# A change to a kernel

A Trainium2 kernel in raw Bass. Each change is traced through the code before it is run; then its result is given, and at the end why.

## The inputs

From the reference program:

~~~python
kernel_name = 'mk_seq_preln_d1_jaxref_r8_9bf31f'
~~~

The reference program's inputs, by name, type and shape:

~~~text
L0_attn_hidden_states: float32 [8, 512, 128]
L0_attn_Wq: float32 [128, 512]
L0_attn_Wk: float32 [128, 512]
L0_attn_Wv: float32 [128, 512]
L0_attn_Wbeta: float32 [128, 64]
L0_attn_Wtg: float32 [128, 64]
L0_attn_mode_logits: float32 [8, 8]
L0_attn_log_decay: float32 [8, 8]
L0_attn_omega_log_scale: float32 [8, 8]
L0_attn_Wg: float32 [128, 512]
L0_attn_Wo: float32 [512, 128]
L0_ffn_gate_w: float32 [8, 128]
L0_ffn_w13_weight: float32 [8, 512, 128]
L0_ffn_w2_weight: float32 [8, 128, 256]
~~~

## The kernel

This version passes the check below. Parts that the changes do not touch are left out, as marked.

~~~python
from contextlib import ExitStack
import concourse.bass as bass
from concourse import mybir
F32 = mybir.dt.float32
ALU = mybir.AluOpType
ACT = mybir.ActivationFunctionType
AX_X = mybir.AxisListType.X
B, T, D = 8, 512, 128
H, DK, DV, M = 8, 64, 64, 8
HALF = DK // 2
C = 32
NC = T // C
SPAN = 64
SUPER = T // SPAN
NSEQ = H * B
NT = T // 128
PAIRS = M // 2
# ... lines 18 to 20 left out
HM = H * M
E_X, GROUPS, INTER = 8, 4, 256
# ... lines 23 to 48 left out
def program(nc, x, Wq, Wk, Wv, Wbeta, Wtg, mode_logits, log_decay, omega_log, Wg, Wo, gate_w, w13, w2,
            c_mat, c_pos, c_col, c_small, out):
    def dram(name, shape):
        return nc.dram_tensor(name, shape, F32, kind="Internal").ap()
    KQ_s = dram("KQ_s", (H, B, 128, NT, 2 * WIN))
    V_s = dram("V_s", (H, B, SPAN, SUPER, DV))
    G_s = dram("G_s", (H, B, 2, M, T))
    EG_s = dram("EG_s", (H, B, M, T))
    COL_s = dram("COL_s", (H, B, 128, 3, PAIRS, SUPER))
# ... lines 58 to 60 left out
    with ExitStack() as whole:
# ... lines 62 to 68 left out
        ident = keep("ident", [128, 128])
        prepare(nc, sems, fresh, x, Wq, Wk, Wv, Wbeta, Wtg, mode_logits, log_decay, omega_log,
                c_mat, c_pos, c_col, ident, XN_s, KQ_s, V_s, G_s, EG_s, COL_s, TAB_s)
        recurrence(nc, sems, fresh, c_mat, ident, KQ_s, V_s, G_s, EG_s, COL_s, TAB_s, O_s)
        experts(nc, sems, fresh, x, Wg, Wo, gate_w, w13, w2, c_small, ident, XN_s, O_s, out)
def prepare(nc, sems, fresh, x, Wq, Wk, Wv, Wbeta, Wtg, mode_logits, log_decay, omega_log,
            c_mat, c_pos, c_col, ident, XN_s, KQ_s, V_s, G_s, EG_s, COL_s, TAB_s):
    with ExitStack() as ctx:
# ... lines 77 to 87 left out
        with nc.Block() as block:
            @block.sync
            def _(sp):
                sp.dma_start(ident[:, :], c_mat[0]).then_inc(loaded, 16)
# ... lines 92 to 127 left out
        project(nc, sems, fresh, x, wq, wk, wv, wbt, rho, tri, ones_c, ident, XN_s, raw, KQ_s, V_s, G_s, EG_s)
        with ExitStack() as part:
            cols = part.enter_context(nc.sbuf_tensor("cols", [128, NSEQ, 3, PAIRS, SUPER], F32))
            with nc.Block() as block:
# ... lines 132 to 144 left out
                def _(act):
                    move(act.copy, exp_out, 1)
# ... lines 147 to 158 left out
def project(nc, sems, fresh, x, wq, wk, wv, wbt, rho, tri, ones_c, ident, XN_s, raw, KQ_s, V_s, G_s, EG_s):
    with ExitStack() as ctx:
# ... lines 161 to 177 left out
        ex = sb("ex", [128, NT, HM])
        gt, gt2, egt = sb("gt", [HM, T]), sb("gt2", [HM, T]), sb("egt", [HM, T])
        bank = [ps(f"bank{i}", [128, 512]) for i in range(8)]
        (loaded, dve_s, act_s, pool_s, std_in, std_out, xn_done, xt_done, xt_copied, proj, freed_q, freed_k,
         freed_v, freed_z, logs_in, logs_out, g_done, sums, exp_in, exp_out, gt_done, scaled, put, k_done) = sems[:24]
        DVE_BEFORE, DVE_TILE = 7, 2
        with nc.Fori(0, B) as b:
            with nc.Block() as block:
# ... lines 186 to 209 left out
                def _(pe):
                    pe.wait_ge(xn_done, 1)
                    for i in range(NT):
                        last = pe.transpose(bank[0][:, 128 * i:128 * i + 128], xs[:, i, :], ident[:, :])
                    last.then_inc(xt_done, 1)
# ... lines 215 to 239 left out
                def _(act):
# ... lines 241 to 243 left out
                    act.wait_ge(xt_done, 1)
                    act.copy(xT[:, :], bank[0][:, :]).then_inc(xt_copied, 1)
                    for i in range(NT):
# ... lines 247 to 250 left out
                        act.copy(qk[:, 0, i, :], bank[o][:, :]).then_inc(freed_q, 1)
                        act.activation(sqq[:, 0, :], bank[o][:, :], ACT.Square).then_inc(freed_q, 1)
                        act.copy(qk[:, 1, i, :], bank[o + 1][:, :])\
                           .then_inc(act_s, 1)
                        act.activation(sqq[:, 1, :], bank[o + 1][:, :], ACT.Square).then_inc(freed_k, 1)
                        act.copy(vv[:, i, :, :], bank[o + 2][:, :].rearrange("p (h d) -> p h d", h=H)).then_inc(freed_v, 1)
# ... lines 257 to 264 left out
                    act.copy(gt[:, :], bank[2][0:HM, :]).then_inc(gt_done, 1)
                    act.wait_ge(gt_done, 1)
                    act.activation(egt[:, :], gt[:, :], ACT.Exp).then_inc(gt_done, 1)
                    act.copy(gt2[:, :].rearrange("m (c d i) -> m c d i", d=2, i=C),
                             bcast(gt[:, :].rearrange("m (c d i) -> m c d i", d=2, i=C)[:, :, 1, :], 2, 2)).then_inc(gt_done, 1)
                    act.wait_ge(exp_in, 1)
                    act.activation(ex[:, :, :], raw[:, 1, bass.ds(b * NT, NT), :], ACT.Exp).then_inc(exp_out, 1)
# ... lines 272 to 275 left out
                def _(dve):
# ... lines 277 to 331 left out
                    v.link(dve.tensor_scalar(raw[:, 1, here, :], ex[:, :, :], -1.0, None, ALU.mult))
# ... lines 333 to 403 left out
def recurrence(nc, sems, fresh, c_mat, ident, KQ_s, V_s, G_s, EG_s, COL_s, TAB_s, O_s):
    GROUP = SUPER // 2
    with ExitStack() as ctx:
# ... lines 407 to 411 left out
        Qd = sb("Qd", [128, 2, PAIRS, T])
        KD = sb("KD", [128, 2, PAIRS, SUPER, DK])
        SC = sb("SC", [128, 3, PAIRS, SUPER, SPAN])
        DB = sb("DB", [128, PAIRS, SUPER, SPAN])
        XO, TM = sb("XO", [128, PAIRS, SUPER, C]), sb("TM", [128, PAIRS, SUPER, C])
        XN, ZM = sb("XN", [128, PAIRS, SUPER, SPAN]), sb("ZM", [128, PAIRS, SUPER, SPAN])
        V = sb("V", [128, 2, SUPER, DV])
        col = sb("col", [128, 2, 3, PAIRS, SUPER])
        decay = sb("decay", [128, 2, PAIRS, SUPER])
# ... lines 421 to 425 left out
        AL, XL, EL = sb("AL", [128, C, C]), sb("XL", [128, C, C]), sb("EL", [128, C * C // 4])
        below = sb("below", [128, SPAN])
        S = sb("S", [128, 2, PAIRS, DV])
        Sdec = sb("Sdec", [128, PAIRS, DV])
        R, W = sb("R", [128, PAIRS, DV]), sb("W", [128, PAIRS, DV])
# ... lines 431 to 436 left out
        (l_win, l_gr, l_eg, l_col, l_v, l_tab, pe_t, act_t, rot_k, rot_q, pe_s, d_ready, d_exp, scored,
         dve_s, qd_done, xt_done, pe_kd, kd_done, pe_m, act_m, pe_r, act_r, pe_w, act_w, pe_f, act_f,
         s_dec, pe_o, act_o, stored, l_const) = sems[:32]
        with nc.Block() as block:
            @block.sync
            def _(sp):
                sp.dma_start(below[:, :], c_mat[3, :, 0:SPAN]).then_inc(l_const, 16)
                sp.wait_ge(l_const, 16)
            @block.vector
            def _(dve):
# ... lines 447 to 449 left out
                for e in range(2):
                    rows = slice(64 * e + C, 64 * e + SPAN)
                    dve.tensor_copy(ZM[rows, :, :, C:], bcast(bcast(ident[rows, rows], 1, SUPER), 1, PAIRS)).then_inc(dve_s, 1)
                dve.wait_ge(dve_s, 8)
        fresh()
        RUNS, WRITES = SUPER, SUPER - 1
        def emit(n0, h0, odd, steps, first=False):
            sets = 1 if first else 0
            def here(eng, sem, dmas, k):
                if k or first:
                    eng.wait_ge(sem, 16 * dmas * (k + 1 if first else k))
            def parts(k):
                return (odd + k) % 2, (odd + k + 1) % 2
            def keys_and_queries(par):
                return slice(0, 3, 2) if par == 0 else slice(1, 3)
            def both_scores(par):
                return slice(0, 2) if par == 0 else slice(0, 3, 2)
            with nc.Block() as block:
                @block.sync
                def _(sp):
                    def load_win(n):
                        sp.dma_start(win[:, :, :], KQ_s.rearrange("h b p i e -> (h b) p i e")[bass.ds(n, 1)].rearrange("a p i e -> p (a i) e")).then_inc(l_win, 16)
                    def load_eg(n, slot):
                        for e in range(2):
                            sp.dma_start(EG[64 * e:64 * e + 64, slot],
                                         EG_s.rearrange("h b m t -> (h b) m t")[bass.ds(n, 1), e::2, :].broadcast_to([64, PAIRS, T])).then_inc(l_eg, 16)
                    def load_g(n):
                        for e in range(2):
                            for u in range(2):
                                at = 64 * e + C * u
                                sp.dma_start(DB[at:at + C].rearrange("p a c i -> p a (c i)"),
                                             G_s.rearrange("h b u m t -> (h b) u m t")[bass.ds(n, 1), u, e::2, :].broadcast_to([C, PAIRS, T])).then_inc(l_gr, 16)
                    def load_tab(h, ks):
                        for k in ks:
                            sp.dma_start(tab[:, k], TAB_s[bass.ds(h, 1), k].rearrange("a p b t -> (a p) b t")).then_inc(l_tab, 16)
                    if first:
                        load_win(n0 + 1)
                        load_tab(h0, range(4))
                        load_g(n0 + 1)
                        load_eg(n0 + 1, (odd + 1) % 2)
                    ran = prepared = loads = 0
                    for k, (runs, prepares, more) in enumerate(steps):
                        now, par = parts(k)
                        if prepares:
                            if k:
                                sp.wait_ge(pe_o, RUNS * k)
                            n = n0 + (k + 1)
                            sp.dma_start(col[:, par], COL_s.rearrange("h b p k a c -> (h b) p k a c")[bass.ds(n, 1)].rearrange("a p k b c -> (a p) k b c")).then_inc(l_col, 16)
                            for e in range(2):
                                sp.dma_start(V[64 * e:64 * e + 64, par],
                                             V_s.rearrange("h b t c e -> (h b) t c e")[bass.ds(n, 1)].rearrange("a t c e -> (a t) c e")).then_inc(l_v, 16)
                            prepared += 1
                        if more:
# ... lines 503 to 516 stand in the diff
                            loads += 1
                        if runs:
                            sp.wait_ge(act_o, k + 1)
                            sp.dma_start(O_s[bass.ds(n0 + k, 1)].rearrange("a (i p) v -> p (a i) v", p=128), O[:, k % 2]).then_inc(stored, 16)
                            ran += 1
                    if ran:
                        sp.wait_ge(stored, 16 * ran)
                    for sem, dmas in ((l_win, 1), (l_gr, 4), (l_eg, 2)):
                        if loads + sets:
                            sp.wait_ge(sem, 16 * dmas * (loads + sets))
                    if prepared:
                        sp.wait_ge(l_v, 32 * prepared)
                        sp.wait_ge(l_col, 16 * prepared)
                    if first or any(more and k == 6 for k, (_, _, more) in enumerate(steps)):
                        sp.wait_ge(l_tab, 64)
                @block.scalar
                def _(act):
                    token_rows = PR[0][:, :].rearrange("p (z a f) -> p z a f", z=2, a=PAIRS)
                    for k, (runs, prepares, more) in enumerate(steps):
# ... lines 536 to 546 stand in the diff
                        def first_block(e):
                            rows = slice(64 * e, 64 * e + C)
                            act.copy(XN[rows, :, :, 0:C], XO[rows, :, :, :]).then_inc(act_m, 1)
                        def transposed(sets, r):
                            act.wait_ge(pe_t, 4 * sets + r + 1)
                            if r == 0 and (k or runs or sets):
                                act.wait_ge(rot_k, NT * (k + 1))
                                act.wait_ge(rot_q, NT * (k + 1))
                            act.copy(kqT[:, r, :], PR[1][:, :]).then_inc(act_t, 1)
                        def exponential(c):
                            if c == 0:
                                act.wait_ge(d_ready, k + 1)
                                act.wait_ge(l_col, 16 * (k + 1))
                            for p in range(PAIRS):
                                last = act.activation(DB[:, p, c, :], DB[:, p, c, :], ACT.Exp, bias=col[:, par, 0, p, c:c + 1])
                            last.then_inc(d_exp, 1)
                        def token_keys(c):
                            if c % 2 == 0:
                                act.wait_ge(pe_kd, GROUP * k + c // 2 + 1)
                            for p in range(PAIRS):
                                last = act.activation(KD[:, par, p, c, :], token_rows[:, c % 2, p, :], ACT.Copy,
                                                      scale=col[:, par, 2, p, c:c + 1])
                            last.then_inc(kd_done, 1)
                        if first and k == 0:
                            for r in range(4):
# ... lines 572 to 592 stand in the diff
                        else:
                            plan = ACT_PLACES if prepares else [1] + [0] * (2 * SUPER - 1)
                            for c in range(SUPER):
                                if c:
                                    act.wait_ge(pe_r, WRITES * k + c)
                                    if c == 1 and k:
                                        act.wait_ge(l_col, 16 * k)
                                        act.wait_ge(qd_done, 5 * k)
                                    for p in range(PAIRS):
                                        last = act.activation(R[:, p, :], KS[:, 0, p, :], ACT.Copy, scale=col[:, now, 1, p, c:c + 1])
                                    last.then_inc(act_r, 1)
                                    if c < WRITES:
                                        for p in range(PAIRS):
                                            last = act.activation(Sdec[:, p, :], S[:, c % 2, p, :], ACT.Copy, scale=decay[:, now, p, c:c + 1])
                                        last.then_inc(s_dec, 1)
# ... lines 608 to 620 stand in the diff
                            act.copy(O[:, k % 2], OB[:, :, :]).then_inc(act_o, 1)
                            for job in jobs:
                                job()
                @block.vector
                def _(dve):
                    v = Chain(dve, dve_s)
                    for k, (runs, prepares, _) in enumerate(steps):
                        now, par = parts(k)
                        if not prepares:
                            continue
                        def only_below():
                            here(dve, l_gr, 4, k)
                            every = DB[:, :, :, :].rearrange("p a c i -> p (a c) i")
                            dve.tensor_tensor(every, every, bcast(below[:, :], 1, PAIRS * SUPER), ALU.add).then_inc(d_ready, 1)
                        def products(query, i):
                            t = slice(128 * i, 128 * i + 128)
                            plane = 2 if query else par
                            if i == 0:
                                if first or k == 7:
                                    dve.wait_ge(l_tab, 64)
                                if k + sets:
                                    dve.wait_ge(act_t, 4 * (k + sets))
                                if k:
                                    dve.wait_ge(pe_o, RUNS * k)
                                    dve.wait_ge(qd_done, 5 * k)
                                    dve.wait_ge(scored, SUPER * k)
                            at = 2 if query else 0
                            v(dve.tensor_tensor(tmpv[:, query], tab[:, at, :, t], bcast(kqT[:, at, t], 1, PAIRS), ALU.mult))
                            v(dve.tensor_tensor(KP[:, plane, :, t], tab[:, at + 1, :, t], bcast(kqT[:, at + 1, t], 1, PAIRS), ALU.mult))
                            marks[query] = v.n
                        def total(query, i):
                            t = slice(128 * i, 128 * i + 128)
                            plane = 2 if query else par
                            v.wait(marks[query])
                            dve.tensor_tensor(KP[:, plane, :, t], KP[:, plane, :, t], tmpv[:, query], ALU.add).then_inc(rot_q if query else rot_k, 1)
                        def rotate(i):
                            if i:
                                dve.wait_ge(rot_k, NT * k + i)
                            products(0, i)
                            if i:
                                dve.wait_ge(rot_q, NT * k + i)
                            products(1, i)
                            total(0, i)
                            total(1, i)
                        marks = [0, 0]
                        def decayed_q():
                            here(dve, l_eg, 2, k)
                            dve.tensor_copy(decay[:, par], EG[:, par, :, SPAN - 1::SPAN]).then_inc(qd_done, 1)
                            dve.wait_ge(rot_q, NT * (k + 1))
                            for i in range(NT):
                                t = slice(128 * i, 128 * i + 128)
                                dve.tensor_tensor(Qd[:, par, :, t], EG[:, par, :, t], KP[:, 2, :, t], ALU.mult).then_inc(qd_done, 1)
                        def take_scores(c):
                            dve.wait_ge(pe_s, SUPER * k + c + 1)
                            dve.wait_ge(d_exp, SUPER * k + c + 1)
                            dve.tensor_tensor(SC[:, both_scores(par), :, c, :],
                                              SP[c % 3][:, :].rearrange("p (a z i) -> p z a i", a=PAIRS, z=2),
                                              bcast(DB[:, :, c, :], 1, 2), ALU.mult).then_inc(scored, 1)
                        def to_lanes():
                            dve.wait_ge(scored, SUPER * (k + 1))
                            v(dve.transpose(AL[:, :, :], SC[:, 0, :, :, 0:C].rearrange("p a c i -> p i (a c)")))
                            v.link(dve.memset(XL[:, :, :], 0.0))
                            v.link(dve.memset(XL[:, :, :].rearrange("p i j -> p (i j)")[:, ::C + 1], 1.0))
                        def eliminate(r):
                            rows, done = C - 1 - r, r + 1
                            e = EL[:, 0:rows * done].rearrange("p (i j) -> p i j", i=rows)
                            v.link(dve.tensor_tensor(e, bcast(AL[:, r + 1:, r], 2, done), bcast(XL[:, r, 0:done], 1, rows), ALU.mult))
# ... lines 688 to 696 stand in the diff
                        rotate(2)
                        take_scores(0)
                        take_scores(1)
                        rotate(3)
                        take_scores(2)
                        take_scores(3)
                        decayed_q()
                        for c in range(4, SUPER):
                            take_scores(c)
                        to_lanes()
                        for r in range(C - 1):
                            eliminate(r)
                        from_lanes()
                @block.tensor
                def _(pe):
                    wins = turned = 0
                    token_rows = PR[0][:, :].rearrange("p (z a f) -> p z a f", z=2, a=PAIRS)
                    for k, (runs, prepares, more) in enumerate(steps):
                        now, par = parts(k)
                        def transposes(sets, r):
                            if r == 0:
# ... lines 718 to 724 stand in the diff
                                pe.wait_ge(act_t, 4 * sets + r)
                            off = WIN * (r // 2) + HALF * (r % 2)
                            for i in range(NT):
                                for e in range(2):
                                    last = pe.matmul(PR[1][64 * e:64 * e + 64, 128 * i:128 * i + 128], win[:, i, off:off + DK],
                                                     ident[:, :], start=True, stop=True)
# ... lines 731 to 745 stand in the diff
                                    for e in range(2):
# ... lines 747 to 754 stand in the diff
                            last.then_inc(pe_m, 1)
                        def scores(c):
                            i = c // 2
                            pe.wait_ge(rot_k, NT * k + i + 1)
                            pe.wait_ge(rot_q, NT * k + i + 1)
                            if c >= 3:
                                pe.wait_ge(scored, SUPER * k + c - 2)
                            elif k:
                                pe.wait_ge(scored, SUPER * k)
                            kq, t0, t1 = keys_and_queries(par), SPAN * c, SPAN * c + C
                            out = SP[c % 3][:, :].rearrange("p (a g i) -> p a g i", a=PAIRS, i=C)
                            for p in range(PAIRS):
                                for e in range(2):
                                    f = slice(64 * e, 64 * e + 64)
                                    pe.matmul(out[64 * e:64 * e + C, p].rearrange("p (z u) i -> p z (u i)", z=2), KP[f, par, p, t0:t1],
                                              KP[f, kq, p, t0:t0 + SPAN], start=True, stop=True)
                                for e in range(2):
                                    f = slice(64 * e, 64 * e + 64)
                                    last = pe.matmul(out[64 * e + C:64 * e + SPAN, p, 0::3, :], KP[f, par, p, t1:t1 + C],
                                                     KP[f, kq, p, t1:t1 + C], start=True, stop=True)
                            last.then_inc(pe_s, 1)
                        def token_keys(c2):
                            pe.wait_ge(rot_k, NT * k + c2 + 1)
# ... lines 778 to 784 stand in the diff
                                    for e in range(2):
                                        f = slice(64 * e, 64 * e + 64)
                                        last = pe.matmul(token_rows[f, z, p, :], KP[f, par, p, t0:t0 + SPAN], ident[f, f], start=True, stop=True)
                            last.then_inc(pe_kd, 1)
                        def read_state(c):
                            pe.wait_ge(act_f, WRITES * k + c)
                            for p in range(PAIRS):
                                for e in range(2):
                                    f = slice(64 * e, 64 * e + 64)
                                    last = pe.matmul(KS[f, 0, p, :], KP[f, now, p, SPAN * c:SPAN * c + SPAN], S[f, c % 2, p, :], start=True, stop=True)
                            last.then_inc(pe_r, 1)
                        def solve_values(c):
# ... lines 797 to 803 stand in the diff
                                    last = pe.matmul(WP[f, 0, p, :], XN[f, p, c, :], V[f, now, c, :], start=(p == 0), stop=(c == 0 and p == PAIRS - 1))
                            if c == 0:
                                last.then_inc(pe_w, 1)
                        def solve_reads(c):
                            pe.wait_ge(act_r, WRITES * k + c)
                            for p in range(PAIRS):
                                for e in range(2):
                                    f = slice(64 * e, 64 * e + 64)
                                    last = pe.matmul(WP[f, 0, p, :], XN[f, p, c, :], R[f, p, :], start=False, stop=(p == PAIRS - 1))
                            last.then_inc(pe_w, 1)
                        def keep_state(c):
                            pe.wait_ge(s_dec, (WRITES - 1) * k + c)
                            pe.matmul(KS[:, 1].rearrange("p a v -> p (a v)"), ident[:, :], Sdec[:, :, :].rearrange("p a v -> p (a v)"),
                                      start=True, stop=False)
                        def write_state(c):
                            if c == 0 and k:
                                pe.wait_ge(kd_done, SUPER * k)
                            for p in range(PAIRS):
                                for e in range(2):
                                    f = slice(64 * e, 64 * e + 64)
                                    last = pe.matmul(KS[f, 1, p, :], KD[f, now, p, c, :], W[f, p, :], start=(c == 0 and p == 0), stop=(p == PAIRS - 1))
# ... lines 825 to 861 stand in the diff
                        else:
# ... lines 863 to 889 stand in the diff
        emit(NSEQ - B, H - 1, 0, [(True, True, k < B - 2) for k in range(B - 1)] + [(True, False, False)])
def experts(nc, sems, fresh, x, Wg, Wo, gate_w, w13, w2, c_small, ident, XN_s, O_s, out):
    KT = H * DV // 128
    IC = 2 * INTER // 128
    with ExitStack() as ctx:
        def sb(name, shape):
            return ctx.enter_context(nc.sbuf_tensor("moe_" + name, shape, F32))
        def ps(name, shape):
            return ctx.enter_context(nc.psum_tensor("moe_" + name, shape, F32))
        wg, wo = sb("wg", [128, H * DV]), sb("wo", [128, KT, D])
        gw, gwT = sb("gw", [E_X, D]), sb("gwT", [D, E_X])
        w13T = sb("w13T", [D, E_X, IC, 128])
        w2T = sb("w2T", [128, E_X, INTER // 128, D])
        earlier = sb("earlier", [128, E_X, E_X])
        earlier_g = sb("earlier_g", [128, GROUPS, GROUPS])
        bank = [ps(f"ebank{i}", [128, 512]) for i in range(8)]
        sm = sems
        with ExitStack() as part:
            nat13 = part.enter_context(nc.sbuf_tensor("nat13", [128, E_X, IC, D], F32))
            nat2 = part.enter_context(nc.sbuf_tensor("nat2", [D, E_X, INTER], F32))
            loaded, turned, copied = sm[:3]
            with nc.Block() as block:
                @block.sync
                def _(sp):
                    sp.dma_start(wg[:, :], Wg).then_inc(loaded, 16)
                    sp.dma_start(wo[:, :, :], Wo.rearrange("(k p) n -> p k n", p=128)).then_inc(loaded, 16)
                    sp.dma_start(gw[:, :], gate_w).then_inc(loaded, 16)
                    sp.dma_start(nat13[:, :, :, :], w13.rearrange("e (i p) d -> p e i d", p=128)).then_inc(loaded, 16)
                    sp.dma_start(nat2[:, :, :], w2.rearrange("e d i -> d e i")).then_inc(loaded, 16)
                    sp.dma_start(earlier[:, :, :].rearrange("p a b -> p (a b)"),
                                 c_small[1:2, 0:64].broadcast_to([128, 64])).then_inc(loaded, 16)
                    sp.dma_start(earlier_g[:, :, :].rearrange("p a b -> p (a b)"),
                                 c_small[1:2, 64:80].broadcast_to([128, 16])).then_inc(loaded, 16)
                    sp.wait_ge(loaded, 7 * 16)
                @block.tensor
                def _(pe):
                    pe.wait_ge(loaded, 7 * 16)
                    pe.transpose(bank[0][:, 0:E_X], gw[:, :], ident[0:E_X, 0:E_X]).then_inc(turned, 1)
                    for e in range(E_X):
                        if e:
                            pe.wait_ge(copied, 1 + 2 * e)
                        for i in range(IC):
                            last = pe.transpose(bank[1][:, 128 * i:128 * i + 128], nat13[:, e, i, :], ident[:, :])
                        last.then_inc(turned, 1)
                        for i in range(INTER // 128):
                            last = pe.transpose(bank[2][:, 128 * i:128 * i + 128], nat2[:, e, 128 * i:128 * i + 128], ident[:, :])
                        last.then_inc(turned, 1)
                @block.vector
                def _(dve):
                    dve.wait_ge(turned, 1)
                    dve.tensor_copy(gwT[:, :], bank[0][:, 0:E_X]).then_inc(copied, 1)
                    for e in range(E_X):
# ... lines 942 to 956 left out
        sc = sb("sc", [128, NT, E_X])
# ... lines 958 to 968 left out
        with nc.Fori(0, B) as b:
            with nc.Block() as block:
# ... lines 971 to 981 left out
                def _(pe):
# ... lines 983 to 985 left out
                    for k in range(KT):
                        for i in range(NT):
                            pe.wait_ge(gated, i + 1)
                            last = pe.transpose(bank[4 + k][:, 128 * i:128 * i + 128], o[:, i, 128 * k:128 * k + 128], ident[:, :])
# ... lines 990 to 997 left out
                    for i in range(NT):
                        last = pe.transpose(bank[1][:, 128 * i:128 * i + 128], xn[:, i, :], ident[:, :])
# ... lines 1000 to 1027 left out
                def _(act):
# ... lines 1029 to 1031 left out
                    for k in range(KT):
                        act.wait_ge(pe_to, k + 1)
                        act.copy(oT[:, k, :], bank[4 + k][:, :]).then_inc(oT_s, 1)
# ... lines 1035 to 1037 left out
                    act.copy(x2T[:, :], bank[1][:, :]).then_inc(x2_s, 1)
                    act.wait_ge(e_in, 1)
                    act.activation(sc[:, :, :], sc[:, :, :], ACT.Exp).then_inc(e_out, 1)
# ... lines 1041 to 1047 left out
                def _(dve):
# ... lines 1049 to 1069 left out
                    dve.tensor_tensor(sc[:, :, :], raw, bcast(red[:, :], 2, E_X), ALU.subtract).then_inc(e_in, 1)
                    dve.wait_ge(e_out, 1)
                    v.link(dve.tensor_reduce(red[:, :], sc[:, :, :], AX_X, ALU.add))
                    v.link(dve.reciprocal(red[:, :], red[:, :]))
                    v.link(dve.tensor_tensor(sc[:, :, :], sc[:, :, :], bcast(red[:, :], 2, E_X), ALU.mult))
                    per = E_X // GROUPS
                    v.link(dve.tensor_tensor(grp[:, :, :], sc[:, :, 0::per], sc[:, :, 1::per], ALU.max))
                    def ranks(values, n, to, one, two, first_wins):
                        for i in range(NT):
                            other = bcast(values[:, i, :], 1, n)
                            own = bcast(values[:, i, :], 2, n)
                            v(dve.tensor_tensor(one[:, i], other, own, ALU.is_equal))
                            v(dve.tensor_tensor(two[:, i], other, own, ALU.is_gt))
                        v.wait()
                        for i in range(NT):
                            v(dve.tensor_tensor(one[:, i], one[:, i], first_wins[:, :, :], ALU.mult))
                        v.wait()
                        v.link(dve.tensor_tensor(one[:, :, :, :], one[:, :, :, :], two[:, :, :, :], ALU.add))
                        v.link(dve.tensor_reduce(to[:, :, :], one[:, :, :, :], AX_X, ALU.add))
                    ranks(grp, GROUPS, rank_g, cg, cg2, earlier_g)
                    v.link(dve.tensor_scalar(rank_g[:, :, :], rank_g[:, :, :], 2.0, None, ALU.is_lt))
                    for j in range(per):
                        v(dve.tensor_tensor(sc[:, :, j::per], sc[:, :, j::per], rank_g[:, :, :], ALU.mult))
                    v.wait()
                    ranks(sc, E_X, rank, ce, ce2, earlier)
                    v.link(dve.tensor_scalar(rank[:, :, :], rank[:, :, :], 2.0, None, ALU.is_lt))
                    v.link(dve.tensor_tensor(comb[:, :, :], sc[:, :, :], rank[:, :, :], ALU.mult))
# ... lines 1097 to 1122 left out
def _constants(np):
    f = np.float32
    at = np.arange(128)
    same = (at[:, None] // SPAN) == (at[None, :] // SPAN)
# ... lines 1127 to 1132 left out
    mat[3, :, C:2 * C] = np.where((at % SPAN >= C)[:, None], below, 0.0)
# ... lines 1134 to 1142 left out
def kernel(**inputs):
# ... lines 1144 to 1149 left out
    for name, a in {**given, **_constants(_np)}.items():
        arrays[f"in_{name}_dram"] = a
        args.append(nc.dram_tensor(f"in_{name}_dram", a.shape, mybir.dt.from_np(a.dtype), kind="ExternalInput").ap())
# ... lines 1153 to 1156 left out
~~~

## The check

Each version is built for the chip and then run in the instruction-level simulator with its race detector on. The run must end, and the outputs must be finite and agree with the reference within bounds. A version can fail by a data race, a semaphore race, a deadlock, NaN or inf, wrong values, a read of memory that it has not written, or a refusal by the build. The simulator fills memory that was never written with NaN and refuses most reads of bytes that still belong to an earlier tile.

## Change 1, to the kernel above

~~~diff
--- before.py
+++ after.py
@@ -503,14 +503,14 @@
                             n = n0 + (k + 2)
                             sp.wait_ge(scored, SUPER * (k + 1))
                             load_g(n)
+                            if k + sets:
+                                sp.wait_ge(pe_t, 4 * (k + sets))
+                            load_win(n)
                             if k == 6:
                                 sp.wait_ge(rot_k, NT * (k + 1))
                                 load_tab(h0 + 1, (0, 1))
                                 sp.wait_ge(rot_q, NT * (k + 1))
                                 load_tab(h0 + 1, (2, 3))
-                            if k + sets:
-                                sp.wait_ge(pe_t, 4 * (k + sets))
-                            load_win(n)
                             if k:
                                 sp.wait_ge(qd_done, 5 * k)
                             load_eg(n, now)
@@ -536,11 +536,9 @@
                         now, par = parts(k)
                         def merged(m, g):
                             cs = slice(GROUP * g, GROUP * g + GROUP)
-                            act.wait_ge(pe_m, 6 * k + 2 * m + g + 1)
+                            act.wait_ge(pe_m, 4 * k + 2 * m + g + 1)
                             got = PR[g][:, :].rearrange("p (a c i) -> p a c i", a=PAIRS, c=GROUP)
                             if m == 0:
-                                act.copy(TM[:, :, cs, :], got).then_inc(act_m, 1)
-                            elif m == 1:
                                 act.activation(ZM[:, :, cs, 0:C], got, ACT.Copy, scale=-1.0).then_inc(act_m, 1)
                             else:
                                 act.copy(XN[:, :, cs, C:], got).then_inc(act_m, 1)
@@ -572,21 +570,24 @@
                                 transposed(0, r)
                         if runs:
                             if k:
-                                act.wait_ge(xt_done, k)
-                            for m in range(3):
-                                merged(m, 0)
-                                if m < 2:
-                                    merged(m, 1)
-                                    first_block(m)
-                        jobs = [lambda: merged(2, 1)] if runs else []
+                                act.wait_ge(xt_done, 2 * k)
+                            first_block(0)
+                            merged(0, 0)
+                            first_block(1)
+                            merged(0, 1)
+                            if prepares:
+                                exponential(0)
+                            merged(1, 0)
+                            if prepares:
+                                exponential(1)
+                                exponential(2)
+                        jobs = [lambda: merged(1, 1)] if runs else []
                         if prepares:
-                            ex = [lambda c=c: exponential(c) for c in range(SUPER)]
+                            ex = [lambda c=c: exponential(c) for c in range(3 if runs else 0, SUPER)]
                             keys = [lambda c=c: token_keys(c) for c in range(SUPER)]
-                            jobs += ex
-                            for r in range(4):
-                                jobs += keys[2 * r:2 * r + 2]
-                                if more:
-                                    jobs.append(lambda r=r: transposed(k + sets, r))
+                            turn = [(lambda r=r: transposed(k + sets, r)) if more else (lambda: None) for r in range(4)]
+                            jobs += ex[0:2] + keys[0:1] + ex[2:] + keys[1:3] + turn[0:1] + keys[3:4] + turn[1:2]
+                            jobs += keys[4:6] + turn[2:3] + keys[6:8] + turn[3:4]
                         if not runs:
                             for job in jobs:
                                 job()
@@ -608,13 +609,15 @@
                                 act.wait_ge(pe_w, RUNS * k + c + 1)
                                 act.copy(W[:, :, :], WP[:, 0]).then_inc(act_w, 1)
                                 for _ in range(plan[2 * c]):
-                                    jobs.pop(0)()
+                                    if jobs:
+                                        jobs.pop(0)()
                                 if c < WRITES:
                                     act.wait_ge(pe_f, WRITES * k + c + 1)
                                     act.copy(S[:, (c + 1) % 2], KS[:, 1]).then_inc(act_f, 1)
                                     act.wait_ge(act_f, WRITES * k + c + 1)
                                 for _ in range(plan[2 * c + 1]):
-                                    jobs.pop(0)()
+                                    if jobs:
+                                        jobs.pop(0)()
                             act.wait_ge(pe_o, RUNS * (k + 1))
                             if k >= 2:
                                 act.wait_ge(stored, 16 * (k - 1))
@@ -688,9 +691,10 @@
                             v.link(dve.tensor_tensor(XL[:, r + 1:, 0:done], XL[:, r + 1:, 0:done], e, ALU.subtract))
                         def from_lanes():
                             if runs:
-                                dve.wait_ge(act_m, 8 * (k + 1))
+                                dve.wait_ge(act_m, 6 * (k + 1))
+                            dve.transpose(TM[:, :, :, :].rearrange("p a c i -> p i (a c)"), XL[:, :, :].rearrange("p i j -> p j i")).then_inc(xt_done, 1)
                             dve.transpose(XO[:, :, :, :].rearrange("p a c i -> p i (a c)"), XL[:, :, :]).then_inc(xt_done, 1)
-                            dve.wait_ge(xt_done, k + 1)
+                            dve.wait_ge(xt_done, 2 * k + 2)
                         only_below()
                         rotate(0)
                         rotate(1)
@@ -718,7 +722,7 @@
                                 if wins:
                                     pe.wait_ge(l_win, 16 * wins)
                                 if runs:
-                                    pe.wait_ge(act_m, 8 * (k + 1))
+                                    pe.wait_ge(act_m, 6 * (k + 1))
                                 elif sets:
                                     pe.wait_ge(act_t, 4 * sets)
                             else:
@@ -731,15 +735,15 @@
                             last.then_inc(pe_t, 1)
                         def merge(m, g):
                             if m == 0 and k:
-                                pe.wait_ge(xt_done, k)
+                                pe.wait_ge(xt_done, 2 * k - 1)
                                 if g == 0:
                                     pe.wait_ge(kd_done, SUPER * k)
                                 else:
                                     pe.wait_ge(act_t, 4 * turned)
                             if m == 1:
-                                pe.wait_ge(act_m, 8 * k + 1 + g)
-                            if m == 2:
-                                pe.wait_ge(act_m, 8 * k + 4 + g)
+                                pe.wait_ge(act_m, 6 * k + 2 + 2 * g)
+                                if g == 0 and k:
+                                    pe.wait_ge(xt_done, 2 * k)
                             for p in range(PAIRS):
                                 for c4 in range(GROUP):
                                     c, at = GROUP * g + c4, C * (GROUP * p + c4)
@@ -747,8 +751,6 @@
                                         one, two = slice(64 * e, 64 * e + C), slice(64 * e + C, 64 * e + SPAN)
                                         to = PR[g][:, at:at + C]
                                         if m == 0:
-                                            last = pe.matmul(to[one], XO[one, p, c, :], ident[one, one], start=True, stop=True)
-                                        elif m == 1:
                                             last = pe.matmul(to[two], SC[one, 0, p, c, C:], TM[one, p, c, :], start=True, stop=True)
                                         else:
                                             last = pe.matmul(to[64 * e:64 * e + SPAN], ZM[two, p, c, :], XO[two, p, c, :], start=True, stop=True)
@@ -778,7 +780,7 @@
                             if c2:
                                 pe.wait_ge(kd_done, 2 * (GROUP * k + c2))
                             elif runs:
-                                pe.wait_ge(act_m, 8 * k + 7)
+                                pe.wait_ge(act_m, 6 * k + 5)
                             for z in range(2):
                                 t0 = SPAN * (2 * c2 + z)
                                 for p in range(PAIRS):
@@ -797,7 +799,7 @@
                             if c == 0 and k:
                                 pe.wait_ge(l_v, 32 * k)
                             if c % GROUP == 0:
-                                pe.wait_ge(act_m, 8 * k + 7 + c // GROUP)
+                                pe.wait_ge(act_m, 6 * k + 5 + c // GROUP)
                             for p in range(PAIRS):
                                 for e in range(2):
                                     f = slice(64 * e, 64 * e + 64)
@@ -825,37 +827,33 @@
                             last.then_inc(pe_f, 1)
                         def place(c):
                             return OB[64 * (c % 2):64 * (c % 2) + 64, c // 2, :]
-                        def output_of_state(c):
+                        def from_within(c, p):
+                            return pe.matmul(place(c), SC[:, 1 + now, p, c, :], W[:, p, :], start=(c == 0 and p == 0), stop=(p == PAIRS - 1))
+                        def outputs(c):
                             if c == 1 and k:
                                 pe.wait_ge(qd_done, 5 * k)
-                            for p in range(PAIRS):
-                                pe.matmul(place(c), Qd[:, now, p, SPAN * c:SPAN * c + SPAN], S[:, c % 2, p, :], start=(p == 0), stop=False)
-                        def output_within(c):
-                            if c == 0 and k:
                                 pe.wait_ge(act_o, k)
                             for p in range(PAIRS):
-                                last = pe.matmul(place(c), SC[:, 1 + now, p, c, :], W[:, p, :], start=(c == 0 and p == 0), stop=(p == PAIRS - 1))
+                                last = from_within(c - 1, p)
+                                if c < SUPER:
+                                    pe.matmul(place(c), Qd[:, now, p, SPAN * c:SPAN * c + SPAN], S[:, c % 2, p, :], start=(p == 0), stop=False)
                             last.then_inc(pe_o, 1)
                         if first and k == 0:
                             wins += 1
                             for r in range(4):
                                 transposes(0, r)
                         if runs:
-                            for m in range(3):
-                                merge(m, 0)
-                                if m < 2:
-                                    merge(m, 1)
-                        jobs = [lambda: merge(2, 1)] if runs else []
+                            merge(0, 0)
+                            merge(0, 1)
+                            merge(1, 0)
+                        jobs = [lambda: merge(1, 1)] if runs else []
                         if prepares:
                             sc = [lambda c=c: scores(c) for c in range(SUPER)]
                             kd = [lambda c=c: token_keys(c) for c in range(GROUP)]
-                            jobs = sc[0:1] + jobs + sc[1:]
                             wins += more
                             turned += more
-                            for r in range(4):
-                                jobs += kd[r:r + 1]
-                                if more:
-                                    jobs.append(lambda r=r: transposes(k + sets, r))
+                            turn = [(lambda r=r: transposes(k + sets, r)) if more else (lambda: None) for r in range(4)]
+                            jobs = sc[0:1] + jobs + sc[1:3] + kd[0:1] + sc[3:] + kd[1:2] + turn[0:2] + kd[2:3] + turn[2:3] + kd[3:4] + turn[3:4]
                         if not runs:
                             for job in jobs:
                                 job()
@@ -863,27 +861,30 @@
                             plan = PE_PLACES if prepares else [0, 1] + [0] * (2 * SUPER - 2)
                             for c in range(SUPER):
                                 if c:
+                                    solve_values(c)
                                     read_state(c)
+                                    outputs(c)
                                 for _ in range(plan[2 * c]):
-                                    jobs.pop(0)()
-                                if c:
-                                    output_of_state(c)
-                                solve_values(c)
-                                if c:
+                                    if jobs:
+                                        jobs.pop(0)()
+                                if c == 0:
+                                    solve_values(c)
+                                else:
                                     solve_reads(c)
                                     if c < WRITES:
                                         keep_state(c)
                                 for _ in range(plan[2 * c + 1]):
-                                    jobs.pop(0)()
+                                    if jobs:
+                                        jobs.pop(0)()
                                 pe.wait_ge(act_w, RUNS * k + c + 1)
                                 if c < WRITES:
                                     write_state(c)
-                                output_within(c)
+                            outputs(SUPER)
                             for job in jobs:
                                 job()
             fresh()
-        PE_PLACES = [1, 2, 1, 0, 1, 1, 1, 1, 1, 0, 0, 1, 0, 1, 0, 1]
-        ACT_PLACES = [1, 2, 0, 2, 0, 2, 0, 2, 0, 0, 0, 2, 0, 1, 2, 0]
+        PE_PLACES = [1, 2, 1, 1, 1, 1, 1, 1, 1, 0, 1, 1, 1, 0, 1, 1]
+        ACT_PLACES = [1, 1, 0, 1, 1, 1, 1, 1, 1, 0, 1, 1, 1, 1, 2, 0]
         emit(-1, 0, 1, [(False, True, True)], first=True)
         with nc.Fori(0, H - 1) as r:
             emit(r * B, r, 0, [(True, True, True)] * B)
~~~

### Trace

**Step 1. Hunks in order.**
- SP: `load_win` and its `pe_t` wait move above the k == 6 table loads.
- ACT `merged`: m = 0 now fills ZM, m = 1 fills XN; `pe_m` is 4 per step.
- ACT schedule: `xt_done` 2k, first blocks first, exponentials 0 to 2 hoisted, new job list.
- ACT pops become guarded by `if jobs`.
- DVE `from_lanes`: TM comes from a second transpose; `xt_done` is 2 per step, `act_m` 6.
- PE `transposes`, `merge`, `token_keys`, `solve_values`: new `act_m` and `xt_done` numbers; the identity merge is gone.
- PE `outputs(c)`: within-part of c-1 interleaved with the state part of c, bank OB.
- PE job list, loop order, both PLACES tables.

**Step 2. SP.** `load_win` at step k waits for `pe_t` 4(k+sets), so the previous set has finished reading `win`. The table loads keep both `rot` waits. `load_eg` keeps `qd_done` 5k. Closed.

**Step 3. Is TM the same matrix?** XO is written through "p i (a c)" from XL[p,i,j] in 32×32 blocks, so XO[j,a,c,i] = X[i,j]. The old TM was XOᵀ, so TM[i,j] = X[i,j]. The new input is "p j i" with the same output view, so block j gives TM[i,a,c,j] = XL[(ac),i,j] = X[i,j]. It matches. The AL transpose already takes a stepped inner input, and both operands are fp32 in SBUF with 32×32 blocks, the shape the Trainium skill gives for the Vector transpose.

**Step 4. `act_m` count.** ACT order is fb0=1, m00=2, fb1=3, m01=4, m10=5, m11=6.
- `merge(1,g)` waits for 6k+2+2g, that is 2 or 4: ZM written and PR[g] read.
- `token_keys(0)` waits for 6k+5, so PR[0] is free.
- `transposes` r = 0 waits for 6(k+1), so PR[1] is free.
- `solve_values` waits for 5 at c = 0 and 6 at c = 4.

`pe_m` order 1,2,3,4 matches 4k+2m+g+1.

**Step 5. `xt_done`.** TM's transpose gives 2k-1 and XO's gives 2k. `merge(0,·)` waits for 2k-1 and reads TM and SC plane 0, whose writes precede it through the `scored` wait in `to_lanes`. `merge(1,0)` adds 2k for XO, and ACT waits for 2k before `first_block`. At k = 0 the preceding block has ended. Rewriting TM and XO waits for `act_m` 6(k+1), after every merge read.

**Step 6. Does ZM's copy read unwritten PSUM?** `merge(0,g)` writes only `to[two]`, while ACT reads all 128 partitions. The `one` rows hold old data: PR[0] has all 512 columns from `token_rows` on both halves, PR[1] from the window transposes, both from the `first` emit. That lands in ZM's `one` rows, and only `ZM[two, ...]` is read. Stale but harmless.

**Step 7. SC plane 0 overwrite.** `take_scores(0)` needs `pe_s` 8k+1, from `scores(0)`, issued after `merge(0,0)`, `merge(0,1)` and `merge(1,0)`. The Trainium skill states that MATMULs complete in program order. The remaining `merge(1,1)` does not touch SC.

**Step 8. OB.** Half c%2 takes group c. `outputs(1)` starts group 0 on partitions 0-63 and group 1 on 64-127. Group 2's `start` is in `outputs(2)`, half 0, after group 0 closed in `outputs(1)`. At `outputs(c)`, the closing group c-1 and opening group c lie in different quadrants, so a bit clear, which covers bank × written quadrants, spares the open one. OB's previous read is covered by `act_o` k at c = 1, now before the first write. `pe_o` still rises 8 per step, the last on `outputs(8)`, which has no state matmul behind it.

**Step 9. W and S lifetimes.** `from_within(c-1)` runs after `write_state(c-1)`. Could ACT have replaced W? The next copy waits for `pe_w` 8k+c+1, from `solve_reads(c)`, after `outputs(c)`. Across steps, `outputs(8)` precedes `solve_values(0)` of step k+1. S[c%2] is read after `read_state(c)`'s `act_f` wait and replaced only after `pe_f` of write c+1. No race there.

**Step 10. WP and KS.** `solve_values(c)` moves earlier, but PE has passed `act_w` 8k+c. `start` at p = 0 clears once per half, and `solve_reads` adds. For KS, `read_state` (start=True) precedes `keep_state`, and none falls between keep and write. `keep_state` follows `act_r`, so ACT has left plane 0. The PSUM declarations are left out; the prior code already kept WP's group open across these other tensors or beside them in part, and eight full tensors (PR 2, SP 3, KS, WP, OB) would fit one bank each, though this cannot be confirmed from the printed lines.

**Step 11. Slots, full step.** PE_PLACES sums to 15 of 17 jobs: sc0 | m11,sc1 | sc2 | kd0 | sc3 | sc4 | sc5 | sc6 | sc7 | – | kd1 | t0 | t1 | – | kd2 | t2, leaving kd3,t3. ACT_PLACES sums to 14 of 18: m11 | ex3 | – | ex4 | k0 | ex5 | ex6 | ex7 | k1 | – | k2 | t0 | k3 | t1 | k4,k5 | –, leaving t2,k6,k7,t3.

- sc6 needs take 3, so ex3, in ACT c = 0. sc7 needs take 4, so ex4, in c = 1.
- kd1 (PE c = 5) needs `kd_done` 2: k1 in ACT c = 4.
- k2 (ACT c = 5, after W) needs kd1, issued before `solve_reads(5)`.
- t1 needs ACT t0 (c = 5). kd2 needs k3 (c = 6). k4 needs kd2, before `solve_reads(7)`.
- Tail: kd3 needs k5; ACT t2 needs PE t2; PE t3 needs ACT t2.
- PE t0 needs the window, loaded after `scored` 8(k+1); sc7 and ex7 are already past.

No cycle.

**Step 12. Hoisted exponentials.** `exponential(0)` sits before m10 and waits for `d_ready` k+1 and `l_col` 16(k+1). The first needs the G load after `scored` 8k and `only_below`; the second needs `pe_o` 8k and SP past `act_o` k. Neither needs this step's ACT work. `d_exp` still counts c = 0..7 in order.

**Step 13. Edge steps.** In `first`, runs is False: ex starts at 0, k0 needs kd0, which follows only sc0 to sc2, so no scored dependency arises. At k = 6 of the last emit, `turn` holds no-ops and `turned` stays 6, so `act_t` 24 is reachable at k = 7. At k = 7, prepares is False: PE runs m11 after `solve_values(0)`, and ACT's plan runs its m11 after W, before `solve_values(4)`.

**Step 14. Weighing.** No fault was found. The riskiest new access is the delayed W read in `from_within(c-1)`, closed by the `pe_w` increment on `solve_reads(c)` issued after `outputs(c)`. The forecast is that the version passes.

Verdict before the run: it passes the check (chance of passing: 90 in 100).

### Result

The version passed the check. It also gave the right result on a Trainium2 chip.

## Why change 1 passed

A near version deadlocked:

~~~text
DeadlockException: Deadlock detected!
simulate(): machine quiescent with 52 timeline(s) still parked — deadlock:
  core 0 I-11234: parked on SemWait { wait: SyncWait { sync_type: semaphore, id: 129, ant_name: Some("phase_29"), wait_mode: sem_ge_imm, wait_value: Some(7), wait_reg: None }, receive_overhead_ns: 0 }
  core 0 I-12526: parked on SemWait { wait: SyncWait { sync_type: semaphore, id: 125, ant_name: Some("phase_25"), wait_mode: sem_ge_imm, wait_value: Some(48), wait_reg: None }, receive_overhead_ns: 8 }
[cut]
~~~

From that version to this one:

~~~diff
--- before.py
+++ after.py
@@ -586,5 +586,5 @@
                             ex = [lambda c=c: exponential(c) for c in range(3 if runs else 0, SUPER)]
                             keys = [lambda c=c: token_keys(c) for c in range(SUPER)]
-                            turn = [lambda r=r: transposed(k + sets, r) for r in range(4 if more else 0)]
+                            turn = [(lambda r=r: transposed(k + sets, r)) if more else (lambda: None) for r in range(4)]
                             jobs += ex[0:2] + keys[0:1] + ex[2:] + keys[1:3] + turn[0:1] + keys[3:4] + turn[1:2]
                             jobs += keys[4:6] + turn[2:3] + keys[6:8] + turn[3:4]
@@ -853,5 +853,5 @@
                             wins += more
                             turned += more
-                            turn = [lambda r=r: transposes(k + sets, r) for r in range(4 if more else 0)]
+                            turn = [(lambda r=r: transposes(k + sets, r)) if more else (lambda: None) for r in range(4)]
                             jobs = sc[0:1] + jobs + sc[1:3] + kd[0:1] + sc[3:] + kd[1:2] + turn[0:2] + kd[2:3] + turn[2:3] + kd[3:4] + turn[3:4]
                         if not runs:
~~~

The easiest break was the job schedule at k = 6 of the last `emit`, where `more` is False. PE and ACT pop jobs by fixed `PE_PLACES` and `ACT_PLACES`. In this version `turn` keeps four `(lambda: None)` entries, so every job keeps its place. PE's `token_keys(2)` stands in the first place of c = 7. It waits for `kd_done` 52, which ACT reaches with its `token_keys(3)` in the first place of c = 6.

The near version left `turn` empty there, and the later jobs moved forward. PE's `token_keys(2)` fell in the second place of c = 5, before `write_state(5)`, needing 52. ACT's `token_keys(3)`, which raises 51 to 52, fell in the second place of c = 5, behind `act.wait_ge(pe_f, WRITES * k + c + 1)` = 48. Only `write_state(5)` brings `pe_f` to 48, so the two engines waited on each other.

The message fits. If `phase_N` is `sems[N]`, `phase_25` is `pe_f` with 48 and `phase_29` is `act_o` with 7, SP's `act_o` wait of k + 1. That naming is likely, not printed; PE's own wait is cut off.

The rule comes from the code: a job with a wait must not stand ahead of an increment that its partner engine needs before it can reach the increment which ends that wait.

The trace in hindsight. The forecast was right. Step 11 decided it: its placement of both engines' jobs is correct, 15 of 17 on PE and 14 of 18 on ACT, with `token_keys(2)` at c = 7 and ACT's `token_keys(3)` at c = 6. Step 13 saw that `turn` holds no-ops at k = 6 but used that only for `act_t` 24. It did not say that the no-ops keep step 11's places valid, the very point that broke the near version.

One supporting remark in step 10 is false: the prior code did not keep WP's group open across other tensors. There `solve_reads(c)` followed `solve_values(c)` directly, and it was OB's group, opened by `output_of_state(c)`, that stayed open across WP and KS. Only this version puts `read_state(c)`, `outputs(c)` and popped jobs between the two WP calls. Step 10's conclusion rested on PSUM declarations left out of the print; the right values in the run support it. The other steps hold.

To carry over. When two engines pop jobs by fixed place tables and some jobs drop out under a flag, place both lists again for the short case, and check each popped wait against the increments that stand behind it on the same engine.
